# A change to a kernel

A Trainium2 kernel in Tile for eight cores. Each change is traced through the code before it is run; then its result is given, and at the end why.

## The inputs

From the reference program:

~~~python
kernel_name = 'mk_sandwich_d1_jaxref_r8_be3f50'
~~~

The reference program's inputs, by name, type and shape, before any split over the cores:

~~~text
L0_attn_x: bfloat16 [8, 1024, 128]
L0_attn_Wq: bfloat16 [512, 128]
L0_attn_Wk: bfloat16 [512, 128]
L0_attn_Wv: bfloat16 [512, 128]
L0_attn_Wo: bfloat16 [128, 512]
L0_ffn_router_prob: bfloat16 [4, 256, 4]
L0_ffn_norm_w: bfloat16 [128]
L0_ffn_norm_b: bfloat16 [128]
L0_ffn_q_w: bfloat16 [128, 128]
L0_ffn_q_b: bfloat16 [128]
L0_ffn_k_w: bfloat16 [128, 128]
L0_ffn_k_b: bfloat16 [128]
L0_ffn_v_w: bfloat16 [128, 128]
L0_ffn_v_b: bfloat16 [128]
L0_ffn_o_w: bfloat16 [128, 128]
L0_ffn_o_b: bfloat16 [128]
~~~

## The kernel

This version passes the check below.

~~~python
import numpy as np
import ml_dtypes
from concourse import mybir
import concourse.bass as bass
F32 = mybir.dt.float32
BF = mybir.dt.bfloat16
ALU = mybir.AluOpType
ACTF = mybir.ActivationFunctionType
AX = mybir.AxisListType
EPS = 1e-5
SHIFT_SLACK = 60.0 * 128.0 ** 0.5
def input_shard_spec():
    return {"L0_attn_x": (("core_a", "core_b", "hbm"), None, None)}
C_IDENT, C_PERM, C_PLACE, C_HMASK, C_TRI, C_CENTER = 0, 128, 256, 512, 516, 644
C_END = C_CENTER + 512
def _consts():
    ident = np.eye(128, dtype=np.float32)
    perm = np.zeros((128, 128), np.float32)
    for j in range(128):
        perm[j ^ 8, j] = 1.0
    place = np.zeros((2, 128, 128), np.float32)
    for g in range(2):
        for h in range(4):
            for r in range(16):
                place[g, 64 * g + 16 * h + r, 32 * h + r] = 1.0
    hmask = np.zeros((128, 4), np.float32)
    for h in range(4):
        hmask[32 * h:32 * h + 32, h] = 1.0
    tri = np.zeros((128, 2, 64), np.float32)
    for a in range(2):
        for p in range(64):
            tri[: min(128, 2 * p + a + 1), a, p] = 1.0
    center = np.zeros((128, 4, 128), np.float32)
    for e in range(4):
        m = 128 >> e
        center[:m, e, :] = -1.0 / 128.0
        center[:m, e, :m] += np.eye(m)
    mats = np.concatenate([ident, perm, place[0], place[1], hmask, tri.reshape(128, 128),
                           center.reshape(128, 512)], axis=1)
    small = np.zeros((128, 8), np.float32)
    for e in range(4):
        small[: 128 >> e, e] = 1.0
    for h in range(4):
        small[32 * h + 16, 4] = 1.0
    small[:, 5] = -0.5
    d = np.arange(128) % 32
    inv = 1.0 / 10000.0 ** (2.0 * d / 64.0)
    ang = inv[:, None] * np.arange(1024)[None, :]
    sign = np.where((np.arange(128) % 64) < 32, -1.0, 1.0)[:, None]
    cos = np.cos(ang).reshape(128, 4, 1, 256)
    sin = (np.sin(ang) * sign).reshape(128, 4, 1, 256)
    rope = np.concatenate([cos, sin], axis=2)
    bf = ml_dtypes.bfloat16
    return mats.astype(bf), small.astype(np.float32), rope.astype(bf)
class _Buf:
    def __init__(self, kind, pool, bufs, shape, dt):
        self.kind, self.pool, self.bufs, self.shape, self.dt = kind, pool, bufs, shape, dt
        self.ops, self.tile = [], None
    def alloc(self):
        self.tile = self.pool.tile(self.shape, self.dt, name=self.kind, tag=self.kind, bufs=self.bufs)
    def __getitem__(self, k):
        return self.tile[k]
class _Op:
    def __init__(self, engs, fn, ready, anchor, name):
        self.engs, self.fn, self.ready, self.anchor, self.name = engs, fn, ready, anchor, name
        self.preds, self.succs, self.bufs = set(), set(), []
        self.end = self.eng = None
UNITS = [(c, p) for c in range(4) for p in range(4)]
ALL2 = [("2", e, g, [j]) for j in range(0, 8) for e, g in ((0, 0), (0, 1), (1, 0))]
ALL2 += [("2", 2, 0, [j, j + 1]) for j in (0, 2, 4, 6)]
ALL2 += [("2", 3, 0, [0, 1, 2, 3]), ("2", 3, 0, [4, 5, 6, 7])]
LAG, RESERVE, RATE, T0, DT = 6, 0, (0, 2, 2, 2), 9.0, 0.9
ROT = 1
LAT = {"P": 0.22, "A": 0.2, "V": 0.16, "G": 0.14, "D": 2.2}
BIAS = {"P": 0.0, "A": 0.0, "V": 0.5, "G": 0.0, "D": 0.0}
SELF = {"P": 0.0, "A": 0.06, "V": 0.07, "G": 0.07, "D": 0.0}
class _Graph:
    def __init__(self):
        self.ops, self.writer, self.readers = [], {}, {}
    def op(self, engs, fn, r=(), w=(), ready=0.0, anchor=None, name=""):
        o = _Op(engs, fn, ready, anchor, name)
        for k in list(r) + list(w):
            b = k[0] if isinstance(k, tuple) else k
            if isinstance(b, _Buf) and b not in o.bufs:
                o.bufs.append(b)
                b.ops.append(o)
        for k in r:
            if k in self.writer:
                o.preds.add(self.writer[k])
            self.readers.setdefault(k, set()).add(o)
        for k in w:
            if k in self.writer:
                o.preds.add(self.writer[k])
            o.preds |= self.readers.get(k, set())
            self.writer[k] = o
            self.readers[k] = set()
        o.preds.discard(o)
        for p in o.preds:
            p.succs.add(o)
        self.ops.append(o)
        return o
    def schedule(self, horizon):
        ops = self.ops
        for o in reversed(ops):
            c = min(o.engs.values())
            lst = (o.anchor if o.anchor is not None else horizon) - (0.0 if o.anchor is not None else c)
            for s in o.succs:
                lst = min(lst, s.lst - c - 0.2)
            o.lst = lst
        free = {"P": 0.0, "A": 0.0, "V": 0.0, "G": 0.0, "D": 0.0}
        allocs = {}
        todo = list(ops)
        order = []
        npred = {o: len(o.preds) for o in ops}
        avail = [o for o in ops if not npred[o]]
        ndone = 0
        while avail:
            best = {}
            for o in avail:
                slot = 0.0
                for b in o.bufs:
                    prev = allocs.setdefault(b.kind, [])
                    if b not in prev and len(prev) >= b.bufs:
                        slot = max([slot] + [99e9 if x.end is None else x.end + LAT[x.eng] for x in prev[-b.bufs].ops])
                if slot > 1e9:
                    continue
                opt = None
                for e, c in o.engs.items():
                    t = max(o.ready, slot, free[e])
                    for p in o.preds:
                        t = max(t, p.end + (SELF[e] if p.eng == e else LAT[p.eng]))
                    if opt is None or t + c + BIAS[e] < opt[0] + opt[2] + BIAS[opt[1]]:
                        opt = (t, e, c)
                best.setdefault(opt[1], []).append((opt[0], o.lst, opt[2], o))
            assert best, [o.name or hex(id(o)) for o in avail]
            pick = None
            for e, cand in best.items():
                t0 = min(x[0] for x in cand)
                x = min((x for x in cand if x[0] <= t0 + 0.1), key=lambda x: (x[1], x[0]))
                if pick is None or x[0] < pick[1][0]:
                    pick = (e, x)
            e, (t, _, c, o) = pick
            o.eng, o.start, o.end = e, t, t + c
            free[e] = o.end
            o.new = [b for b in o.bufs if b not in allocs[b.kind]]
            for b in o.new:
                allocs[b.kind].append(b)
            order.append(o)
            avail.remove(o)
            for s in o.succs:
                npred[s] -= 1
                if not npred[s]:
                    avail.append(s)
        assert len(order) == len(ops), [o.name for o in ops if o.end is None][:20]
        return order
def kernel(tc, ins, outs):
    nc = tc.nc
    out = outs[0]
    PS = bass.MemoryType.PSUM
    mats_np, small_np, rope_np = _consts()
    mats_d = nc.inline_tensor(mats_np, "k_mats")
    small_d = nc.inline_tensor(small_np, "k_small")
    rope_d = nc.inline_tensor(rope_np.reshape(128, 2048), "k_rope")
    with (
        tc.tile_pool(name="const", bufs=1) as cp,
        tc.tile_pool(name="work", bufs=2) as wp,
        tc.tile_pool(name="ps_s", bufs=2, space=PS) as ps_s,
        tc.tile_pool(name="ps_mm", bufs=2, space=PS) as ps_mm,
        tc.tile_pool(name="ps_a1", bufs=1, space=PS) as ps_a1,
        tc.tile_pool(name="ps_a2", bufs=1, space=PS) as ps_a2,
    ):
        every = [cp.tile([128, 8, 256], BF, name=f"every{e}") for e in range(4)]
        with (
            tc.collective(replica_groups=[list(range(8))], shared_outs=[t[:] for t in every], sems=4) as cc,
            tc.manual_schedule(engines={mybir.EngineType.PE, mybir.EngineType.Activation, mybir.EngineType.DVE,
                                        mybir.EngineType.Pool}),
        ):
            _program(tc, ins, out, (mats_d, small_d, rope_d), cp, wp, ps_s, ps_mm, ps_a1, ps_a2, every, cc)
def _program(tc, ins, out, consts, cp, wp, ps_s, ps_mm, ps_a1, ps_a2, every, cc):
    nc = tc.nc
    mats_d, small_d, rope_d = consts
    V, A, G, T, SP = nc.vector, nc.scalar, nc.gpsimd, nc.tensor, nc.sync
    ENG = {"A": A, "V": V, "G": G, "P": T, "D": SP}
    nosync = mybir.DependencyInfo(mybir.DependencyClass.NoSync, mybir.DependencyReason.DATA)
    graph = _Graph()
    op = graph.op
    def mm(shape, dt=F32):
        return _Buf("mm", ps_mm, 2, shape, dt)
    def wk(kind, shape, dt, bufs):
        return _Buf(kind, wp, bufs, shape, dt)
    def cA(n):
        return 0.05 + n * 0.000833
    def cV(n, rate=1, ptr=False):
        return (n / rate + (125 if ptr else 65)) / 960.0
    def cP(*ns):
        return sum(max(0.03, n / 2000.0) for n in ns)
    def copy(eng, o, i):
        if eng is A:
            A.copy(o, i)
        else:
            eng.tensor_copy(out=o, in_=i)
    def affine(eng, o, i, scale, bias):
        if eng is A:
            A.activation(o, i, ACTF.Identity, bias=bias, scale=1.0 if scale is None else scale)
        elif scale is None:
            eng.tensor_scalar(out=o, in0=i, scalar1=bias, scalar2=None, op0=ALU.add)
        else:
            eng.tensor_scalar(out=o, in0=i, scalar1=scale, scalar2=bias, op0=ALU.mult, op1=ALU.add)
    x_sb = cp.tile([128, 4, 2, 128], BF, name="x_sb")
    x_v = ins["L0_attn_x"][0].rearrange("(c p t) e -> c p (t e)", p=128, t=2)
    mats = cp.tile([128, C_END], BF, name="mats")
    w_nat = {n: cp.tile([128, 4, 128], BF, name="nat_" + n) for n in ("Wq", "Wk", "Wv")}
    def load_w(eng, n):
        eng.dma_start(out=w_nat[n][:].rearrange("p t e -> p (t e)"),
                      in_=ins["L0_attn_" + n][:, :].rearrange("(p t) e -> p (t e)", t=4))
    rope = cp.tile([128, 4, 2, 256], BF, name="rope")
    rope_dv = rope_d[:, :].rearrange("p (c k t) -> p c k t", c=4, k=2)
    wo_nat = cp.tile([128, 512], BF, name="nat_Wo")
    small = cp.tile([128, 8], F32, name="small")
    f_nat = cp.tile([128, 4, 128], BF, name="f_nat")
    cols = cp.tile([128, 5], BF, name="cols")
    SP.dma_start(out=x_sb[:, 0].rearrange("p t e -> p (t e)"), in_=x_v[0])
    A.dma_start(out=mats[:, 0:256], in_=mats_d[:, 0:256])
    G.dma_start(out=small[:], in_=small_d[:, :])
    load_w(SP, "Wq")
    load_w(A, "Wk")
    SP.dma_start(out=rope[:, 0:1], in_=rope_dv[:, 0:1])
    load_w(A, "Wv")
    SP.dma_start(out=mats[:, 256:C_END], in_=mats_d[:, 256:C_END])
    SP.dma_start(out=x_sb[:, 1].rearrange("p t e -> p (t e)"), in_=x_v[1])
    SP.dma_start(out=rope[:, 1:4], in_=rope_dv[:, 1:4])
    for c in range(2, 4):
        SP.dma_start(out=x_sb[:, c].rearrange("p t e -> p (t e)"), in_=x_v[c])
    SP.dma_start(out=wo_nat[:], in_=ins["L0_attn_Wo"][:, :])
    for i, n in enumerate(("q", "k", "v", "o")):
        SP.dma_start(out=f_nat[:, i, :], in_=ins[f"L0_ffn_{n}_w"][:, :])
    with nc.allow_non_contiguous_dma(reason="tiny bias vectors"):
        for i, n in enumerate(("norm_w", "norm_b", "q_b", "v_b", "o_b")):
            SP.dma_start(out=cols[:, i:i + 1], in_=ins["L0_ffn_" + n][:].unsqueeze(1))
    R_X = [2.5, 5.5, 7.5, 8.0]
    R_ID, R_W, R_ROPE, R_LATE = 3.0, {"Wq": 3.3, "Wk": 3.7, "Wv": 4.5}, [4.0, 7.0, 7.0, 7.0], 12.0
    ident = mats[:, C_IDENT:C_IDENT + 128]
    perm = mats[:, C_PERM:C_PERM + 128]
    place = [mats[:, C_PLACE:C_PLACE + 128], mats[:, C_PLACE + 128:C_PLACE + 256]]
    hmask = mats[:, C_HMASK:C_HMASK + 4]
    tri = mats[:, C_TRI:C_TRI + 128]
    center = mats[:, C_CENTER:C_CENTER + 512]
    expo = small[:, 5:6]
    NQ = 6
    qbd = [cp.tile([128, 2, 256], BF, name=f"qbd{k}") for k in range(NQ)]
    zeros = cp.tile([128, 512], BF, name="zeros")
    vaug = cp.tile([128, 8, 8, 65], BF, name="vaug")
    v2aug = cp.tile([128, 8, 8, 17], BF, name="v2aug")
    kT = [cp.tile([128, 1024], BF, name=f"kT{p}") for p in range(4)]
    k2T = cp.tile([128, 2, 1024], BF, name="k2T")
    negA = [cp.tile([128, 2, 128], BF, name=f"negA{i}") for i in range(2)]
    attn2 = [cp.tile([128, 2, 128], BF, name=f"attn2_{e}") for e in range(4)]
    recs = cp.tile([128, 64 + 30], F32, name="recs")
    ptl = [cp.tile([128, 2, 512], BF, name=f"ptl{i}") for i in range(3)]
    acc2 = ps_a2.tile([128, 30, 17], F32, name="acc2")
    warm = cp.tile([128, 8], F32, name="warm")
    def zero(t, pat):
        return lambda e: e.memset(t[:].rearrange(pat).bitcast(F32), 0.0)
    qix = {(c, p): (4 * p + c) % NQ for c in range(4) for p in range(4)}
    op({"V": 0.3}, zero(zeros, "p t -> p t"), w=["zeros"])
    for i in range(NQ):
        op({"V": 0.3, "G": 0.25}, zero(qbd[i], "p b t -> p (b t)"), w=[("q", i), ("qh", i)])
    op({"A": 1.4}, lambda e: A.activation(warm[:], zeros[:, 0:8], ACTF.Exp), r=["zeros"])
    op({"G": 0.3}, lambda e: G.memset(vaug[:, :, :, 64:65], 1.0), w=[("v", j) for j in range(8)])
    for i in range(3):
        op({"G": 0.3}, lambda e, i=i: G.memset(ptl[i][:, 1].rearrange("p (b t) -> p b t", b=4)[:, :, 0:64], 0.0),
           w=[("ptl", i)])
    op({"G": 0.3}, lambda e: G.memset(v2aug[:, :, :, 16:17], 1.0), w=[("v2", j) for j in range(8)])
    for i in range(2):
        op({"G": 0.14}, zero(negA[i], "p a t -> p (a t)"), w=[("negA", i)])
    for e_ in range(1, 4):
        op({"G": 0.14}, zero(attn2[e_], "p a t -> p (a t)"), w=[("attn2", e_)])
    op({"P": 0.45}, lambda e: T.matmul(acc2[:].rearrange("p a d -> p (a d)"), lhsT=zeros[:, 0:128], rhs=zeros[:, 0:510],
                                       start=True, stop=False, skip_group_check=True), r=["zeros"], w=["acc2"])
    def stats(src_key, src_fn, tag, centered=False):
        st, mv = wk("st" + tag, [128, 2, 6], F32, 2), wk("mv" + tag, [128, 2, 2], F32, 4)
        for a in range(2):
            op({"V": cV(128)}, lambda e, a=a: V.bn_stats(out=st[:, a, :], in_=src_fn(a)), r=[src_key], w=[st] if a == 0 else [(st, 1)])
        for a in range(2):
            op({"V": 0.075}, lambda e, a=a: V.bn_aggr(out=mv[:, a, :], in_=st[:, a, :]),
               r=[st, (st, 1)], w=[mv] if a == 0 else [(mv, 1)])
        return mv
    def rsqrt(src, tag, s1, s2, bufs=4):
        va, r = wk("va" + tag, [128, 2], F32, 2), wk("r" + tag, [128, 2], F32, bufs)
        if s2 is None:
            op({"V": 0.07}, lambda e: V.tensor_scalar(out=va[:], in0=src[:, :, 1], scalar1=s1, scalar2=None, op0=ALU.add),
               r=[src, (src, 1)], w=[va])
        else:
            op({"V": 0.07}, lambda e: V.tensor_scalar(out=va[:], in0=src[:, :, 1], scalar1=s1, scalar2=s2,
                                                      op0=ALU.mult, op1=ALU.add), r=[src, (src, 1)], w=[va])
        op({"G": 0.66}, lambda e: G.tensor_tensor(out=r[:], in0=va[:], in1=expo.to_broadcast([128, 2]), op=ALU.pow),
           r=[va], w=[r], ready=3.5)
        return r
    xnT = [cp.tile([128, 256], BF, name=f"xnT{c}") for c in range(4)]
    wT = {}
    def ln(c):
        xc = x_sb[:, c]
        op({"D": 0.0}, lambda e: None, w=[("x", c)], ready=R_X[c] - 2.2)
        mv = stats(("x", c), lambda a: xc[:, a, :], "x")
        r = rsqrt(mv, "x", EPS, None)
        xn = wk("xn", [128, 2, 128], BF, 2)
        for a in range(2):
            op({"V": 0.22, "G": 0.57}, lambda e, a=a: e.tensor_scalar(out=xn[:, a, :], in0=xc[:, a, :], scalar1=mv[:, a, 0:1],
                                                           scalar2=r[:, a:a + 1], op0=ALU.subtract, op1=ALU.mult),
               r=[("x", c), mv, (mv, 1), r], w=[xn] if a == 0 else [(xn, 1)])
        pt = mm([128, 2, 128], BF)
        def tr(e):
            for a in range(2):
                T.transpose(pt[:, a, :], xn[:, a, :], ident)
        op({"P": cP(128, 128)}, tr, r=[xn, (xn, 1)], w=[pt], ready=R_ID)
        op({"A": cA(256), "V": cV(256)}, lambda e: copy(e, xnT[c][:].rearrange("e (p a) -> e a p", a=2), pt[:]),
           r=[pt], w=[("xnT", c)], name=f"xnT{c}")
    def wt(name, idm, suffix):
        pt = mm([128, 4, 128], BF)
        def tr(e):
            for t in range(4):
                T.transpose(pt[:, t, :], w_nat[name][:, t, :], idm)
        op({"P": cP(128, 128, 128, 128)}, tr, w=[pt], ready=max(R_ID, R_W[name]))
        w = wT[name + suffix] = cp.tile([128, 512], BF, name="T_" + name + suffix)
        op({"A": cA(512), "V": cV(512)}, lambda e: copy(e, w[:].rearrange("e (p t) -> e t p", t=4), pt[:]), r=[pt],
           w=[("w", name + suffix)], name="w" + name + suffix)
    def qk(c, p):
        sl = slice(128 * p, 128 * p + 128)
        ta, tb = (wk(n, [128, 2, 256], BF, 4) for n in ("ta", "tb"))
        if c < ROT:
            for k, (sfx, t) in enumerate((("", ta), ("R", tb))):
                pa = mm([128, 2, 256])
                def proj(e, pa=pa, sfx=sfx):
                    T.matmul(pa[:, 0, :], lhsT=wT["Wq" + sfx][:, sl], rhs=xnT[c][:], start=True, stop=True)
                    T.matmul(pa[:, 1, :], lhsT=wT["Wk" + sfx][:, sl], rhs=xnT[c][:], start=True, stop=True)
                op({"P": cP(256, 256)}, proj, r=[("w", "Wq" + sfx), ("w", "Wk" + sfx), ("xnT", c)], w=[pa],
                   name=f"proj{c}{p}")
                op({"V": cV(512)}, lambda e, pa=pa, t=t, k=k: V.tensor_tensor(
                    out=t[:], in0=pa[:], in1=rope[:, c, k:k + 1, :].to_broadcast([128, 2, 256]), op=ALU.mult),
                   r=[pa], w=[t], ready=R_ROPE[c], name=f"rope{c}{p}")
        else:
            pa = mm([128, 2, 256])
            qs, qw = (wk(n, [128, 2, 256], BF, 4) for n in ("qs", "qw"))
            def proj(e):
                T.matmul(pa[:, 0, :], lhsT=wT["Wq"][:, sl], rhs=xnT[c][:], start=True, stop=True)
                T.matmul(pa[:, 1, :], lhsT=wT["Wk"][:, sl], rhs=xnT[c][:], start=True, stop=True)
            op({"P": cP(256, 256)}, proj, r=[("w", "Wq"), ("w", "Wk"), ("xnT", c)], w=[pa], name=f"proj{c}{p}")
            op({"A": cA(512), "V": cV(512)}, lambda e: copy(e, qs[:], pa[:]), r=[pa], w=[qs], name=f"qkev{c}{p}")
            def swap(e):
                for i in range(4):
                    SP.dma_start(out=qw[32 * i:32 * i + 32], in_=qs[32 * (i ^ 1):32 * (i ^ 1) + 32])
            op({"D": 0.3}, swap, r=[qs], w=[qw], name=f"swap{c}{p}")
            for k, (src, t) in enumerate(((qs, ta), (qw, tb))):
                op({"V": cV(512, 2), "G": 1.24}, lambda e, src=src, t=t, k=k: e.tensor_tensor(
                    out=t[:], in0=src[:], in1=rope[:, c, k:k + 1, :].to_broadcast([128, 2, 256]), op=ALU.mult),
                   r=[src], w=[t], ready=R_ROPE[c], name=f"rope{c}{p}")
        op({"V": cV(256, 2), "G": 0.62}, lambda e: e.tensor_tensor(
            out=kT[p][:, 256 * c:256 * c + 256], in0=ta[:, 1, :], in1=tb[:, 1, :], op=ALU.add), r=[ta, tb],
           w=[("k", c, p)])
        for b in range(2):
            rs = slice(64 * b, 64 * b + 64)
            op({"V": cV(256, 2), "G": 0.62}, lambda e, b=b, rs=rs: e.tensor_tensor(
                out=qbd[qix[c, p]][rs, b, :], in0=ta[rs, 0, :], in1=tb[rs, 0, :], op=ALU.add),
               r=[ta, tb], w=[("q", qix[c, p])] if b == 0 else [("qh", qix[c, p])])
    def vproj(c):
        for a in range(2):
            pv = mm([128, 8, 64])
            op({"P": cP(512)}, lambda e, pv=pv, a=a: T.matmul(
                pv[:].rearrange("p h d -> p (h d)"), lhsT=xnT[c][:, 128 * a:128 * a + 128], rhs=wT["Wv"][:],
                start=True, stop=True), r=[("xnT", c), ("w", "Wv")], w=[pv])
            op({"A": cA(512), "V": cV(512)}, lambda e, pv=pv, a=a: copy(e, vaug[:, 2 * c + a, :, 0:64], pv[:]),
               r=[pv], w=[("v", 2 * c + a)])
    woT = cp.tile([128, 4, 128], BF, name="woT")
    fT = cp.tile([128, 5, 128], BF, name="fT")
    owT = cp.tile([128, 4, 128], BF, name="owT")
    qbias = cp.tile([128, 2], F32, name="qbias")
    colf = cp.tile([128, 5], F32, name="colf")
    wseg = cp.tile([128, 3, 4], F32, name="wseg")
    obB = cp.tile([128, 128], BF, name="obB")
    def late():
        op({"D": 0.0}, lambda e: None, w=["late"], ready=R_LATE - 2.2)
        pt = mm([128, 4, 128])
        def f(e):
            for t in range(4):
                T.matmul(pt[:, t, :], lhsT=wo_nat[:, 128 * t:128 * t + 128], rhs=center[:, 0:128], start=True, stop=True)
        op({"P": cP(128, 128, 128, 128)}, f, r=["late"], w=[pt])
        op({"A": cA(512), "V": cV(512)}, lambda e: copy(e, woT[:], pt[:]), r=[pt], w=["woT"])
        pt2 = mm([128, 5, 128], BF)
        def f2(e):
            for g in range(2):
                T.transpose(pt2[:, g, :], f_nat[:, 0, :], place[g])
                T.transpose(pt2[:, 2 + g, :], f_nat[:, 1, :], place[g])
            T.transpose(pt2[:, 4, :], f_nat[:, 2, :], ident)
        op({"P": cP(128) * 5}, f2, r=["late"], w=[pt2])
        op({"A": cA(640), "V": cV(640)}, lambda e: copy(e, fT[:], pt2[:]), r=[pt2], w=["fT"])
        pt3 = mm([128, 512])
        op({"P": cP(512)}, lambda e: T.matmul(pt3[:], lhsT=f_nat[:, 3, :], rhs=center, start=True, stop=True),
           r=["late"], w=[pt3])
        op({"A": cA(512), "V": cV(512)}, lambda e: copy(e, owT[:].rearrange("p a d -> p (a d)"), pt3[:]), r=[pt3], w=["owT"])
        pb = mm([128, 2])
        def f4(e):
            for g in range(2):
                T.matmul(pb[:, g:g + 1], lhsT=place[g], rhs=cols[:, 2:3], start=True, stop=True)
        op({"P": 0.1}, f4, r=["late"], w=[pb])
        op({"V": 0.07}, lambda e: V.tensor_copy(out=qbias[:], in_=pb[:]), r=[pb], w=["qbias"])
        op({"V": 0.07}, lambda e: V.tensor_copy(out=colf[:], in_=cols[:]), r=["late"], w=["colf"])
        for i in range(3):
            k = (0, 1, 3)[i]
            op({"V": 0.12}, lambda e, i=i, k=k: V.tensor_scalar(out=wseg[:, i, :], in0=small[:, 0:4], scalar1=colf[:, k:k + 1],
                                                           scalar2=None, op0=ALU.mult), r=["colf"], w=[("wseg", i)])
        op({"V": 0.1, "G": 0.3}, lambda e: e.tensor_copy(out=obB[:], in_=cols[:, 4:5].to_broadcast([128, 128])),
           r=["late"], w=["obB"])
    nlast = [0]
    def step1(c, p, jj, anchor, acc):
        last = jj == 2 * c
        q = qbd[qix[c, p]][:]
        s = _Buf("s", ps_s, 2, [128, 2, 512], F32)
        keys = [("k", c_, p) for c_ in sorted({jj // 2, c})]
        def qkf(e):
            for u in range(2):
                kt = kT[p][:, 128 * (jj + u):128 * (jj + u) + 128]
                if last and u == 1:
                    T.matmul(s[:, 1, 0:256].rearrange("p (b a t) -> p b a t", b=2, a=2), lhsT=kt,
                             rhs=q[:, :, 128:256].rearrange("p b (t a) -> p b a t", a=2), start=True, stop=True)
                else:
                    T.matmul(s[:, u, :].rearrange("p (b a t) -> p b a t", b=2, a=2), lhsT=kt,
                             rhs=q.rearrange("p b (t a) -> p b a t", a=2), start=True, stop=True)
        op({"P": cP(512, 256) if last else cP(512, 512)}, qkf, r=[("q", qix[c, p]), ("qh", qix[c, p])] + keys, w=[s],
           name=f"qk{c}{p}{jj}")
        if last:
            i = nlast[0] % 3
            nlast[0] += 1
            t = ptl[i]
            hi = t[:, 1].rearrange("p (b a t) -> p b a t", b=2, a=2)[:, :, :, 64:128]
            lo = t[:, 0].rearrange("p (b a t) -> p b a t", b=2, a=2)[:, :, :, 0:64]
            op({"A": cA(512)}, lambda e: A.activation(t[:, 0], s[:, 0, :], ACTF.Exp, scale=0.125), r=[s],
               w=[("ptl", i)], anchor=anchor)
            op({"A": cA(256)}, lambda e: A.activation(
                hi, s[:, 1, 0:256].rearrange("p (b a t) -> p b a t", b=2, a=2), ACTF.Exp, scale=0.125), r=[s],
               w=[("ptlh", i)], anchor=anchor)
            mk = tri.rearrange("p (a t) -> p a t", a=2).unsqueeze(1).to_broadcast([128, 2, 2, 64])
            op({"V": cV(256, 2), "G": 0.6}, lambda e: e.tensor_tensor(out=lo, in0=lo, in1=mk, op=ALU.mult),
               w=[("ptl", i)])
            op({"V": cV(256, 2), "G": 0.6}, lambda e: e.tensor_tensor(out=hi, in0=hi, in1=mk, op=ALU.mult),
               w=[("ptlh", i)])
            rd = [("ptl", i), ("ptlh", i)]
            pt = t
        else:
            pt = wk("pt", [128, 2, 512], BF, 8)
            op({"A": cA(1024)}, lambda e: A.activation(pt[:], s[:], ACTF.Exp, scale=0.125), r=[s], w=[pt], anchor=anchor)
            rd = [pt]
        def pvf(e):
            first = None
            for u in range(2):
                j = jj + u
                for b in range(2):
                    for a in range(2):
                        o0 = 256 * b + 128 * a
                        m_ = T.matmul(acc[:, 2 * a + b, :], lhsT=pt[:, u, o0:o0 + 128], rhs=vaug[:, j, 2 * p + b, :],
                                      start=(j == 0 and a == 0 and b == 0), stop=last and u == 1, skip_group_check=True)
                        if j == 0:
                            if first is None:
                                first = m_
                            else:
                                tc.add_manual_dep(m_.ins, first.ins.name, nosync, reason="bank clear first")
        op({"P": 0.3}, pvf, r=rd + [("v", jj), ("v", jj + 1), "a1"], w=[acc], name=f"pv{c}{p}{jj}")
    def fin(c, p, acc):
        rec = recs[:, 16 * c + 4 * p:16 * c + 4 * p + 4]
        at = wk("at", [128, 4, 64], BF, 16)
        op({"V": 0.1}, lambda e: V.reciprocal(out=rec, in_=acc[:, :, 64]), r=[acc], w=[("rec", c, p)])
        op({"V": cV(256)}, lambda e: V.tensor_tensor(out=at[:], in0=acc[:, :, 0:64],
                                                     in1=rec.unsqueeze(2).to_broadcast([128, 4, 64]), op=ALU.mult),
           r=[acc, ("rec", c, p)], w=[at, "a1"])
        pt = mm([128, 2, 128], BF)
        def tr(e):
            for a in range(2):
                T.transpose(pt[:, a, :], at[:, 2 * a:2 * a + 2, :].rearrange("p b d -> p (b d)"), ident)
        op({"P": cP(128, 128)}, tr, r=[at], w=[pt])
        aT = wk(f"aT{p}", [128, 2, 128], BF, 4)
        op({"A": cA(256), "V": cV(256, 2)}, lambda e: copy(e, aT[:], pt[:]), r=[pt], w=[aT])
        return aT
    x1k, tck = {}, {}
    k0bd = cp.tile([128, 2, 4, 64], BF, name="k0bd")
    q2bd = {}
    def post(c, aTs):
        po = mm([128, 2, 128])
        def f(e):
            for a in range(2):
                for p in range(4):
                    T.matmul(po[:, a, :], lhsT=aTs[p][:, a, :], rhs=woT[:, p, :], start=(p == 0), stop=(p == 3))
        op({"P": cP(128) * 8}, f, r=aTs + ["woT"], w=[po], name=f"oproj{c}")
        mv = stats(po, lambda a: po[:, a, :], "o")
        r = rsqrt(mv, "o", EPS, None)
        x1 = x1k[c] = cp.tile([128, 2, 128], F32, name=f"x1_{c}")
        for a in range(2):
            op({"V": 0.263}, lambda e, a=a: V.scalar_tensor_tensor(
                out=x1[:, a, :], in0=po[:, a, :], scalar=r[:, a:a + 1], in1=x_sb[:, c, a, :], op0=ALU.mult, op1=ALU.add),
               r=[po, r, ("x", c)], w=[("x1", c, a)])
        op({"V": 0.0}, lambda e: None, r=[("x1", c, 0), ("x1", c, 1)], w=[("x1", c)])
        mt = stats(("x1", c), lambda a: x1[:, a, :], "t")
        rz = rsqrt(mt, "z", 1.0 + EPS, EPS * EPS)
        z = wk("z", [128, 2, 128], BF, 2)
        for a in range(2):
            op({"V": 0.256}, lambda e, a=a: e.tensor_scalar(out=z[:, a, :], in0=x1[:, a, :], scalar1=mt[:, a, 0:1],
                                                            scalar2=rz[:, a:a + 1], op0=ALU.subtract, op1=ALU.mult),
               r=[("x1", c), mt, (mt, 1), rz], w=[z] if a == 0 else [(z, 1)])
        pz = mm([128, 2, 128], BF)
        def tr(e):
            for a in range(2):
                T.transpose(pz[:, a, :], z[:, a, :], ident)
        op({"P": cP(128, 128)}, tr, r=[z, (z, 1)], w=[pz])
        zT = wk("zT", [128, 256], BF, 4)
        op({"A": cA(256), "V": cV(256, 1, True)}, lambda e: affine(
            e, zT[:], pz[:].rearrange("p a t -> p (a t)"), wseg[:, 0, c:c + 1], wseg[:, 1, c:c + 1]),
           r=[pz, ("wseg", 0), ("wseg", 1)], w=[zT], name=f"zT{c}")
        rt = rsqrt(mt, "t", EPS, None)
        tc_ = tck[c] = cp.tile([128, 2, 128], F32, name=f"tc{c}")
        for a in range(2):
            op({"V": 0.256, "G": 0.57}, lambda e, a=a: e.tensor_scalar(
                out=tc_[:, a, :], in0=x1[:, a, :], scalar1=mt[:, a, 0:1], scalar2=rt[:, a:a + 1], op0=ALU.subtract,
                op1=ALU.mult), r=[("x1", c), mt, (mt, 1), rt], w=[("tc", c, a)])
        nh = 8 >> c
        hh = min(nh, 4)
        pk = mm([128, 2, 256])
        def kf(e):
            for g in range(2):
                T.matmul(pk[:, g, :], lhsT=fT[:, 2 + g, :], rhs=zT[:], start=True, stop=True)
        op({"P": cP(256, 256)}, kf, r=[zT, "fT"], w=[pk])
        op({"A": cA(512), "V": cV(512, 1, True)}, lambda e: affine(
            e, k2T[:, :, 256 * c:256 * c + 256], pk[:], None, small[:, 4:5]), r=[pk], w=[("k2", c)])
        pv = mm([128, 2, 8, 16])
        def vf(e):
            for a in range(2):
                T.matmul(pv[:, a].rearrange("p h d -> p (h d)"), lhsT=zT[:, 128 * a:128 * a + 128], rhs=fT[:, 4, :],
                         start=True, stop=True)
        op({"P": cP(128, 128)}, vf, r=[zT, "fT"], w=[pv])
        op({"A": cA(256), "V": cV(256)}, lambda e: copy(e, v2aug[:, 2 * c:2 * c + 2, :, 0:16], pv[:]),
           r=[pv], w=[("v2", 2 * c), ("v2", 2 * c + 1)])
        if c == 0:
            for g in range(2):
                op({"G": 0.6}, lambda e, g=g: G.tensor_tensor(
                    out=k0bd[:, g], in0=k2T[:, g, 0:64].unsqueeze(1).to_broadcast([128, 4, 64]),
                    in1=hmask.unsqueeze(2).to_broadcast([128, 4, 64]), op=ALU.mult), r=[("k2", 0)], w=[("k0bd", g)])
        for g in range((nh + 3) // 4):
            pq, qp = mm([128, 256]), wk("qp", [128, 256], BF, 5)
            op({"P": cP(256)}, lambda e, pq=pq, g=g: T.matmul(pq[:], lhsT=fT[:, g, :], rhs=zT[:], start=True, stop=True),
               r=[zT, "fT"], w=[pq])
            op({"A": cA(256), "V": cV(256, 1, True)}, lambda e, pq=pq, qp=qp, g=g: affine(
                e, qp[:], pq[:], None, qbias[:, g:g + 1]), r=[pq, "qbias"], w=[qp])
            mx = wk("mx", [128, 2, 4], F32, 5)
            s0 = mm([128, 2, 4, 64])
            def s0f(e, s0=s0, qp=qp, g=g):
                for a in range(2):
                    T.matmul(s0[:, a, 0:hh, :].rearrange("p h k -> p (h k)"), lhsT=qp[:, 128 * a:128 * a + 128],
                             rhs=k0bd[:, g, 0:hh, :].rearrange("p h k -> p (h k)"), start=True, stop=True)
            op({"P": cP(64 * hh, 64 * hh)}, s0f, r=[qp, ("k0bd", g)], w=[s0])
            op({"V": cV(128 * hh)}, lambda e, s0=s0, mx=mx: V.tensor_reduce(
                out=mx[:, :, 0:hh], in_=s0[:, :, 0:hh, :], axis=AX.X, op=ALU.max), r=[s0], w=[mx])
            na = negA[g]
            op({"V": 0.07}, lambda e, mx=mx, na=na: V.tensor_scalar(
                out=na[:].rearrange("p a (h r) -> p a h r", h=4)[:, :, 0:hh, 16], in0=mx[:, :, 0:hh],
                scalar1=-1.0, scalar2=-SHIFT_SLACK, op0=ALU.mult, op1=ALU.add), r=[mx], w=[("negA", g)])
            pq2 = mm([128, 256])
            def qf(e, pq2=pq2, g=g, na=na):
                T.matmul(pq2[:], lhsT=fT[:, g, :], rhs=zT[:], start=True, stop=False, skip_group_check=True)
                for a in range(2):
                    T.matmul(pq2[:, 128 * a:128 * a + 128], lhsT=na[:, a, :], rhs=ident, start=False, stop=(a == 1),
                             skip_group_check=True)
            op({"P": cP(256, 128, 128)}, qf, r=[zT, "fT", ("negA", g)], w=[pq2])
            qb = q2bd[c, g] = cp.tile([128, hh, 256], BF, name=f"q2bd{c}_{g}")
            op({"V": cV(256 * hh, 1, True)}, lambda e, pq2=pq2, qb=qb, g=g: V.scalar_tensor_tensor(
                out=qb[:], in0=pq2[:].unsqueeze(1).to_broadcast([128, hh, 256]), scalar=qbias[:, g:g + 1],
                in1=hmask[:, 0:hh].unsqueeze(2).to_broadcast([128, hh, 256]), op0=ALU.add, op1=ALU.mult),
               r=[pq2, "qbias"], w=[("q2", c, g)], name=f"q2bd{c}{g}")
    abase = [0, 16, 24, 28]
    def step2(e_, g, js, anchor):
        nh = 8 >> e_
        hh = min(nh, 4)
        w = hh * 256
        tot = w * len(js)
        s = _Buf("s", ps_s, 2, [128, 2, 512], F32)
        pt = wk("pt", [128, 2, 512], BF, 8)
        def qkf(e):
            qv = q2bd[e_, g][:].rearrange("p h t -> p (h t)")
            sv = s[:].rearrange("p u t -> p (u t)")
            for i, j in enumerate(js):
                for n0 in range(0, w, 512):
                    n1 = min(n0 + 512, w)
                    T.matmul(sv[:, i * w + n0:i * w + n1], lhsT=k2T[:, g, 128 * j:128 * j + 128], rhs=qv[:, n0:n1],
                             start=True, stop=True, skip_group_check=True)
        op({"P": tot / 2000.0}, qkf, r=[("q2", e_, g)] + [("k2", j // 2) for j in js[::2]], w=[s])
        op({"A": cA(tot)}, lambda e: A.activation(pt[:].rearrange("p u t -> p (u t)")[:, 0:tot],
                                                  s[:].rearrange("p u t -> p (u t)")[:, 0:tot], ACTF.Exp,
                                                  scale=128.0 ** -0.5), r=[s], w=[pt], anchor=anchor)
        def pvf(e):
            pv = pt[:].rearrange("p u t -> p (u t)")
            for i, j in enumerate(js):
                for h in range(hh):
                    for a in range(2):
                        o0 = i * w + 256 * h + 128 * a
                        T.matmul(acc2[:, abase[e_] + a * nh + 4 * g + h, :], lhsT=pv[:, o0:o0 + 128],
                                 rhs=v2aug[:, j, 4 * g + h, :], start=False, stop=(j == 7), skip_group_check=True)
        op({"P": 0.026 * tot / 128}, pvf, r=[pt, "acc2"] + [("v2", j) for j in js] + [("acc2", e_)])
    out_v = out[:, :, :].rearrange("r (c p a) e -> c p r (a e)", p=128, a=2)
    stg = [cp.tile([128, 256], BF, name=f"stg{e}") for e in range(4)]
    def seg(e_):
        nh = 8 >> e_
        n = 2 * nh
        ac = acc2[:, abase[e_]:abase[e_] + n, :]
        rec = recs[:, 64 + abase[e_]:64 + abase[e_] + n]
        op({"V": 0.1}, lambda e: V.reciprocal(out=rec, in_=ac[:, :, 16]), r=["acc2"], w=[("acc2", e_)])
        op({"V": cV(16 * n)}, lambda e: V.tensor_tensor(
            out=attn2[e_][:, :, 0:16 * nh].rearrange("p a (h d) -> p a h d", h=nh),
            in0=ac[:, :, 0:16].rearrange("p (a h) d -> p a h d", a=2),
            in1=rec.rearrange("p (a h) -> p a h", a=2).unsqueeze(3).to_broadcast([128, 2, nh, 16]), op=ALU.mult),
           r=[("acc2", e_)], w=[("attn2", e_)])
        pt, aT = mm([128, 2, 128], BF), wk("a2T", [128, 2, 128], BF, 2)
        def tr(e):
            for a in range(2):
                T.transpose(pt[:, a, :], attn2[e_][:, a, :], ident)
        op({"P": cP(128, 128)}, tr, r=[("attn2", e_)], w=[pt])
        op({"A": cA(256), "V": cV(256, 1, True)}, lambda e: affine(e, aT[:], pt[:], None, wseg[:, 2, e_:e_ + 1]),
           r=[pt, ("wseg", 2)], w=[aT])
        po = mm([128, 2, 128])
        def of(e):
            for a in range(2):
                T.matmul(po[:, a, :], lhsT=obB[:], rhs=center[:, 128 * e_:128 * e_ + 128], start=True, stop=False)
                T.matmul(po[:, a, :], lhsT=aT[:, a, :], rhs=owT[:, e_, :], start=False, stop=True)
        op({"P": cP(128) * 4}, of, r=[aT, "obB", "owT"], w=[po])
        gt = wk("gt", [128, 2, 128], F32, 2)
        op({"V": cV(256)}, lambda e: V.tensor_tensor(out=gt[:], in0=po[:], in1=tck[e_][:], op=ALU.add),
           r=[po, ("tc", e_, 0), ("tc", e_, 1)], w=[gt])
        mv = stats(gt, lambda a: gt[:, a, :], "g")
        r = rsqrt(mv, "g", EPS, None)
        for a in range(2):
            op({"V": 0.263}, lambda e, a=a: V.scalar_tensor_tensor(
                out=stg[e_][:, 128 * a:128 * a + 128], in0=gt[:, a, :], scalar=r[:, a:a + 1], in1=x1k[e_][:, a, :],
                op0=ALU.mult, op1=ALU.add), r=[gt, r, ("x1", e_)], w=[("stg", e_, a)])
        op({"G": 0.1}, lambda e: cc.remote_dma_broadcast_einops(
            every[e_][:], stg[e_][:], remote_sem=cc.sems[e_], repeat="R p f -> S p R f"),
           r=[("stg", e_, 0), ("stg", e_, 1)], w=["bc", ("every", e_)])
        def fin_(e):
            cc.wait_inc(cc.sems[e_], 16, acquire=[every[e_][:]])
            SP.dma_start(out=out_v[e_], in_=every[e_][:])
        op({"D": 3.0}, fin_, r=[("every", e_)])
    ln(0)
    wt("Wq", ident, "")
    wt("Wk", ident, "")
    wt("Wq", perm, "R")
    wt("Wk", perm, "R")
    plan, queue, wait = [], [], []
    for i, (c, p) in enumerate(UNITS):
        for jj in range(0, 2 * c + 2, 2):
            plan.append(("1", c, p, jj))
            for k in list(wait):
                wait.remove(k)
                if k[0] > 1:
                    wait.append((k[0] - 1, k[1]))
                else:
                    d = k[1]
                    queue += [q for q in ALL2 if max(q[1], q[3][-1] // 2) == d]
            if RATE[c] and len(plan) % RATE[c] == 0 and len(queue) > RESERVE:
                plan.append(queue.pop(0))
        if all((c, p_) in UNITS[:i + 1] for p_ in range(4)):
            wait.append((LAG, c))
    rest = [q for q in ALL2 if q not in plan]
    rest.sort(key=lambda q: (max(q[1], q[3][-1] // 2) == 3, q[1]))
    plan += rest
    when, t = {}, T0
    for q in plan:
        when[repr(q)] = t
        t += DT
    aTs = {}
    seen = set()
    def stage2(c):
        post(c, [aTs[c, p] for p in range(4)])
        for q in plan:
            if q[0] == "2" and max(q[1], q[3][-1] // 2) == c:
                step2(q[1], q[2], q[3], when[repr(q)])
    for c, p in UNITS:
        if c and c not in seen:
            ln(c)
        qk(c, p)
        if not seen:
            wt("Wv", ident, "")
        if c not in seen:
            vproj(c)
        seen.add(c)
        acc = _Buf("a1", ps_a1, 1, [128, 4, 65], F32)
        for jj in range(0, 2 * c + 2, 2):
            step1(c, p, jj, when[repr(("1", c, p, jj))], acc)
        aTs[c, p] = fin(c, p, acc)
        if (c, p) == UNITS[2]:
            late()
        if all((c, p_) in aTs for p_ in range(4)):
            stage2(c)
    for e_ in range(4):
        seg(e_)
    for o in graph.schedule(t + 12.0):
        for b in o.new:
            b.alloc()
        o.fn(ENG[o.eng])
~~~

## The check

Each version is built for the chip and then run in the instruction-level simulator with its race detector on. The run must end, and the outputs must be finite and agree with the reference within bounds. A version can fail by a data race, a semaphore race, a deadlock, NaN or inf, wrong values, a read of memory that it has not written, or a refusal by the build. The simulator fills memory that was never written with NaN and refuses most reads of bytes that still belong to an earlier tile. Tile gives a tile its slot at its first write; tiles of one tag take their slots in the order in which the code first writes them, while other ready work may be reordered; a deadlock over slots is found when the kernel is built.

## Change 1, to the kernel above

~~~diff
--- before.py
+++ after.py
@@ -71,7 +71,7 @@
 ALL2 += [("2", 3, 0, [0, 1, 2, 3]), ("2", 3, 0, [4, 5, 6, 7])]
 LAG, RESERVE, RATE, T0, DT = 6, 0, (0, 2, 2, 2), 9.0, 0.9
 ROT = 1
-LAT = {"P": 0.22, "A": 0.2, "V": 0.16, "G": 0.14, "D": 2.2}
+LAT = {"P": 0.22, "A": 0.2, "V": 0.16, "G": 0.14, "D": 2.0}
 BIAS = {"P": 0.0, "A": 0.0, "V": 0.5, "G": 0.0, "D": 0.0}
 SELF = {"P": 0.0, "A": 0.06, "V": 0.07, "G": 0.07, "D": 0.0}
 class _Graph:
@@ -347,9 +347,10 @@
             op({"P": cP(256, 256)}, proj, r=[("w", "Wq"), ("w", "Wk"), ("xnT", c)], w=[pa], name=f"proj{c}{p}")
             op({"A": cA(512), "V": cV(512)}, lambda e: copy(e, qs[:], pa[:]), r=[pa], w=[qs], name=f"qkev{c}{p}")
             def swap(e):
-                for i in range(4):
-                    SP.dma_start(out=qw[32 * i:32 * i + 32], in_=qs[32 * (i ^ 1):32 * (i ^ 1) + 32])
-            op({"D": 0.3}, swap, r=[qs], w=[qw], name=f"swap{c}{p}")
+                for h in range(2):
+                    SP.dma_start(out=qw[:].rearrange("(b h r) k t -> h b r (k t)", b=2, h=2)[h],
+                                 in_=qs[:].rearrange("(b h r) k t -> h b r (k t)", b=2, h=2)[1 - h])
+            op({"D": 1.15}, swap, r=[qs], w=[qw], name=f"swap{c}{p}")
             for k, (src, t) in enumerate(((qs, ta), (qw, tb))):
                 op({"V": cV(512, 2), "G": 1.24}, lambda e, src=src, t=t, k=k: e.tensor_tensor(
                     out=t[:], in0=src[:], in1=rope[:, c, k:k + 1, :].to_broadcast([128, 2, 256]), op=ALU.mult),
~~~

### Trace

1. The diff, in order.
   - Hunk 1: `LAT["D"]` goes from 2.2 to 2.0, a number of the Python list scheduler. It touches no buffer.
   - Hunk 2: `swap` replaces four 32-partition DMAs with two DMAs over four-dimensional rearranged views of `qs` and `qw` (tags "qs" and "qw", 4 bufs, [128, 2, 256] BF). The op cost goes from 0.3 to 1.15. Tags, shapes, r and w keys are unchanged.

2. Can hunk 1 or the new cost break order? `schedule` uses `LAT` and `engs` only to choose times, engines and the emitted order. An op enters `avail` only when `npred[s]` reaches 0, so graph predecessors still come first in emission. A buffer allocation waits until every op of `prev[-b.bufs]` has an `end`. The emitted order may change, but semaphores are generated from tile accesses. This closes on `if slot > 1e9: continue` and the `npred` count.

3. Does the permutation name the right partitions on paper? With b=2 and h=2 over 128, r is 32, and partition = 64b + 32h + r. At h=0, the destination is partitions 0-31 and 64-95, and the source (1-h=1) is 32-63 and 96-127. At h=1, the destination is 32-63 and 96-127, and the source is 0-31 and 64-95. The old loop gave 0←32, 32←0, 64←96, 96←64. The two mappings are equal if every axis means what the rearrange string says.

4. What access pattern results? A row of `qs` is 2·256 = 512 elements, or 1024 bytes. After indexing `[h]`, the view has dims b (step 64 rows, count 2), r (step one row, count 32) and (k t) (step 1, count 512). The axes b and r cannot merge: 32 rows of r end 32 rows short of the next b. Thus dim 0 has count 2, and the second, non-leading dim steps whole partitions. Both sides have this form, and both are in SBUF.

5. Is that form addressed as written? The Trainium skill, DMA page, states that an SBUF-side DMA pattern whose non-leading dim steps whole partitions builds and runs but mis-addresses. The partition comes from dim 0 only, and later steps run inside that partition's row. Its exemption is a destination walked through a DGE shape register; the printed lines use a plain `SP.dma_start` with static views.

6. Following that rule for the first trip, c=1, p=0 (`c < ROT` excludes c=0), h=0. Dim 0 reaches source partitions 32 and 96 and destination partitions 0 and 64. The r dim then moves 512 elements at a time along the partition: 32 · 1024 = 32768 bytes from the base of `qs`, though the tile has 1024 there. So 31744 bytes past the tile are read and as many past `qw` are written. Trip h=1 does the same from source partitions 0 and 64 into 32 and 96. A middle unit (c=2, p=1) and the last (c=3, p=3) have identical patterns on other slots.

7. What happens downstream? Of `qw`, only partitions 0, 32, 64 and 96 would receive their own row. The op for `(qw, tb)` reads `src[:]` across all 128 partitions, so 124 partitions of `qw` are read without having been written by any instruction; no other line writes `qw`. The source bytes past `qs` belong to neighbouring work tiles or to nothing, and the overrun past `qw` lands on neighbouring tiles.

8. Could the build stop it first? Element counts agree on both sides (2·32·512), dtypes match, and there is no cast, so HWDGE is legal. The skill says only the plain transposed form is rejected, and this is not one. Descriptors number 64 runs over k=2 engines, 32 each, far below 65,535. The build is therefore not the expected place of failure.

9. Do the two DMAs race with each other? As the rearrange string reads, the destinations are disjoint and the sources only read. As addressed in step 6, they use different partitions (0 and 64 against 32 and 96), so they still do not meet. Overlap with neighbouring tiles that nothing orders is possible, but depends on placement.

10. Weighing: the scheduler edits are harmless, and the intended permutation is correct. The fault is the partition step in a later dim. Its first consequence under the skill's rule is access past the tile and reads of unwritten `qw`, ahead of wrong values or a placement-dependent race. The doubt is whether the simulator applies flat indexing, under which step 3 would hold and the version would pass. The forecast is an out-of-bounds or unwritten read.

Verdict before the run: it reads memory that it has not written, or goes out of bounds (chance of passing: 42 in 100).

### Result

The version read memory that it had not written, or went out of bounds.

~~~text
concourse.bass_interp.WorkerFailure: Worker process crashed during simulation: 1 (exit code 1), 2 (exit code 1), 3 (exit code 1), 4 (exit code 1), 5 (exit code 1), 6 (exit code 1), 7 (exit code 1), 8 (exit code 1)
Worker 1 raised ValueError: qs_429: access pattern [[32768, 2], [1, 16384]] at element offset 16384, with 2-byte elements, spans bytes [0, 32768) of each partition, counted from the tensor's first byte there, but the tensor's bytes there are [0, 1024). On trn2 a run past the end does not wrap into the next partition: it lands on whatever is allocated after the tensor in the same one. Keep the access inside the tensor, or allocate one tensor that covers the whole range
(The other workers' errors are in this exception's `raised`, and on stderr.)
~~~

## Why change 1 failed

Another version passed the same check. Against the failing version (the hunks that bear on the fault; one other is left out):

~~~diff
--- before.py
+++ after.py
@@ -324,6 +325,23 @@
         w = wT[name + suffix] = cp.tile([128, 512], BF, name="T_" + name + suffix)
         op({"A": cA(512), "V": cV(512)}, lambda e: copy(e, w[:].rearrange("e (p t) -> e t p", t=4), pt[:]), r=[pt],
            w=[("w", name + suffix)], name="w" + name + suffix)
+    swapped = {}
+    def swap_group(c, pg):
+        qs, qw = (wk(n, [128, GROUP, 2, 256], BF, 6 // GROUP) for n in ("qs", "qw"))
+        for i in range(GROUP):
+            pa = mm([128, 2, 256])
+            sl = slice(128 * (GROUP * pg + i), 128 * (GROUP * pg + i) + 128)
+            def proj(e, pa=pa, sl=sl):
+                T.matmul(pa[:, 0, :], lhsT=wT["Wq"][:, sl], rhs=xnT[c][:], start=True, stop=True)
+                T.matmul(pa[:, 1, :], lhsT=wT["Wk"][:, sl], rhs=xnT[c][:], start=True, stop=True)
+            op({"P": cP(256, 256)}, proj, r=[("w", "Wq"), ("w", "Wk"), ("xnT", c)], w=[pa], name=f"proj{c}{pg}")
+            op({"A": cA(512), "V": cV(512)}, lambda e, pa=pa, i=i: copy(e, qs[:, i], pa[:]), r=[pa], w=[(qs, i)],
+               name=f"qkev{c}{pg}")
+        def swap(e):
+            for i in range(4):
+                SP.dma_start(out=qw[32 * i:32 * i + 32], in_=qs[32 * (i ^ 1):32 * (i ^ 1) + 32])
+        op({"D": 2.2}, swap, r=[(qs, i) for i in range(GROUP)], w=[qw], name=f"swap{c}{pg}")
+        return qs, qw
     def qk(c, p):
         sl = slice(128 * p, 128 * p + 128)
         ta, tb = (wk(n, [128, 2, 256], BF, 4) for n in ("ta", "tb"))
@@ -339,22 +357,13 @@
                     out=t[:], in0=pa[:], in1=rope[:, c, k:k + 1, :].to_broadcast([128, 2, 256]), op=ALU.mult),
                    r=[pa], w=[t], ready=R_ROPE[c], name=f"rope{c}{p}")
         else:
-            pa = mm([128, 2, 256])
-            qs, qw = (wk(n, [128, 2, 256], BF, 4) for n in ("qs", "qw"))
-            def proj(e):
-                T.matmul(pa[:, 0, :], lhsT=wT["Wq"][:, sl], rhs=xnT[c][:], start=True, stop=True)
-                T.matmul(pa[:, 1, :], lhsT=wT["Wk"][:, sl], rhs=xnT[c][:], start=True, stop=True)
-            op({"P": cP(256, 256)}, proj, r=[("w", "Wq"), ("w", "Wk"), ("xnT", c)], w=[pa], name=f"proj{c}{p}")
-            op({"A": cA(512), "V": cV(512)}, lambda e: copy(e, qs[:], pa[:]), r=[pa], w=[qs], name=f"qkev{c}{p}")
-            def swap(e):
-                for h in range(2):
-                    SP.dma_start(out=qw[:].rearrange("(b h r) k t -> h b r (k t)", b=2, h=2)[h],
-                                 in_=qs[:].rearrange("(b h r) k t -> h b r (k t)", b=2, h=2)[1 - h])
-            op({"D": 1.15}, swap, r=[qs], w=[qw], name=f"swap{c}{p}")
+            if (c, p // GROUP) not in swapped:
+                swapped[c, p // GROUP] = swap_group(c, p // GROUP)
+            (qs, qw), i = swapped[c, p // GROUP], p % GROUP
             for k, (src, t) in enumerate(((qs, ta), (qw, tb))):
                 op({"V": cV(512, 2), "G": 1.24}, lambda e, src=src, t=t, k=k: e.tensor_tensor(
-                    out=t[:], in0=src[:], in1=rope[:, c, k:k + 1, :].to_broadcast([128, 2, 256]), op=ALU.mult),
-                   r=[src], w=[t], ready=R_ROPE[c], name=f"rope{c}{p}")
+                    out=t[:], in0=src[:, i], in1=rope[:, c, k:k + 1, :].to_broadcast([128, 2, 256]), op=ALU.mult),
+                   r=[src, (src, i)], w=[t], ready=R_ROPE[c], name=f"rope{c}{p}")
         op({"V": cV(256, 2), "G": 0.62}, lambda e: e.tensor_tensor(
             out=kT[p][:, 256 * c:256 * c + 256], in0=ta[:, 1, :], in1=tb[:, 1, :], op=ALU.add), r=[ta, tb],
            w=[("k", c, p)])
~~~

The first `swap` DMA (h=0) reads `qs[:].rearrange("(b h r) k t -> h b r (k t)", b=2, h=2)[1 - h]`. A row of `qs` is 2·256 = 512 elements, 1024 bytes. The dimensions become b (64·512 = 32768 elements, count 2) and r with (k t), which merge to [1, 32·512 = 16384]. The offset 16384 is 32 rows. That is the printed `[[32768, 2], [1, 16384]]`. Partitions come from dim 0 alone, so only 32 and 96 are reached, and the r steps run on inside each: 16384·2 = 32768 bytes where the tile has 1024. The message states this rule, and the skill's SBUF and DMA pages agree. Each core's worker crashed in the simulation, not in the build.

The repair deletes this swap and puts in `swap_group`: `out=qw[32 * i:32 * i + 32], in_=qs[32 * (i ^ 1):32 * (i ^ 1) + 32]`. Dim 0 then steps one row over 32 partitions and the later dimensions stay inside the row, so the fault is cured, not silenced. The first kernel's `swap` had the same slices.

On a chip the version would go wrong too (not run): the DMA page reports, as measured on trn2, that such patterns build, run and read or write bytes beyond the tile.

The trace in hindsight. The right cause was reached: steps 4 to 6 decided it, and their 32768 and 31744 bytes recount correctly.

Step 8, "64 runs over k=2 engines, 32 each": the printed source pattern has merged r with (k t), giving 2 runs of 32768 bytes, one for each engine.

Step 9, "they use different partitions (0 and 64 against 32 and 96)": that counts destinations only. The h=0 source is on 32 and 96, the very partitions that h=1 writes, so a `qw` overrun could meet the `qs` read there, depending on placement.

The result settles step 10's doubt about flat indexing: the simulator refuses the run past the row. Step 7's unwritten `qw` was not reached; the repair's four slices write all of `qw`.

To carry over. When a rearranged SBUF view becomes a DMA operand, write out its steps and check that only dim 0 moves across partitions and that the later dimensions stay within one row's bytes.
